# Autocorrelation attention, masked mixing, linear layer, then an int8-quantized product

A Trainium2 kernel in raw Bass, and a series of changes to it. Each change is traced through the code, then its result is given.

Thirty-two batches are handled as 16 pairs of 64 channels, so a pair fills 128 partitions. For each pair, PE transforms the rows and forms autocorrelations, ACT and DVE turn the six largest lags into `x1`, and PE then multiplies `x1` with the converted masks (`difference`) and with the weights (`linear`), each weight and `x1` value split into high and low F32R parts. The result `h2` is transposed, its absolute maxima go column by column into `amax_cols`, and a second loop over the pairs quantizes it and multiplies it with integer weights. The engines run separate programs, with a prologue for the first pairs, and hand data over by counting semaphores. Many tiles share bytes through `over`, for example the weight stages on `sign` and `xs0`.

## The inputs

The reference program's inputs, by name, type and shape:

~~~text
x: float32 [32, 64, 1024]
itok_B_0_15: int32 [32]
condB_coeff: float32 [32]
mask_Bx4096x4096_ik1: int32 [32, 1024, 1024]
L0_cond_weights: float32 [16, 64, 64]
L0_cond2_W: float32 [1024, 1024]
L0_cond2_b: float32 [1024]
L0_ffn_w_int: int8 [1024, 1024]
L0_ffn_w_scale: float32 []
L0_ffn_bias: float32 [1024]
~~~

## The kernel

This version passes the check below. Parts that the changes do not touch are left out, as marked.

~~~python
from contextlib import ExitStack
import numpy as np
import concourse.bass as bass
from concourse import mybir
F32 = mybir.dt.float32
F32R = mybir.dt.float32r
BF16 = mybir.dt.bfloat16
I32 = mybir.dt.int32
I8 = mybir.dt.int8
U32 = mybir.dt.uint32
ALU = mybir.AluOpType
ACT = mybir.ActivationFunctionType
AX = mybir.AxisListType
P = 128
B, C, L = 32, 64, 1024
PAIRS = B * C // P
HALF = L // 2
KC = L // P
QT = L // 4
TAU = QT + 2
TOPK = 6
NCOND = 16
MAGIC = 12582912.0
NB = 4
RING = 3 * NB
KEPT = PAIRS - 2
DVE_CONV, ACT_CONV = 5, 3
def transform_tables():
# ... lines 29 to 44 left out
    return (fwd.astype(np.float32), inv.transpose(1, 0, 2).copy().astype(np.float32), alt.astype(np.float32),
            np.eye(P, dtype=np.float32))
def wait(eng, sem, value):
    if not isinstance(value, int) or value > 0:
        eng.wait_ge(sem, value)
def adaln_attn_ffn(nc, x_in, itok, coeff, mask, cond_w, w2t, b2, wqt, w_scale, bias, t_fwd, t_inv, t_alt, t_eye, out):
    x_rows = x_in.rearrange("(n a) c t -> n (a c) t", a=2)
    out_rows = out.rearrange("(n a) c t -> n (a c) t", a=2)
    mask_units = mask.rearrange("b (u k p) o -> b u p k o", k=2, p=P)
    x1_dram = nc.dram_tensor("x1_scratch", (PAIRS, P, L), F32, kind="Internal").ap()
    h2_dram = nc.dram_tensor("h2_scratch", (PAIRS, P, KC, P), F32, kind="Internal").ap()
    with ExitStack() as ctx:
        place = {}
        def sb(name, shape, dt):
            place[name] = -(-nc.sbuf_base // 32) * 32
            return ctx.enter_context(nc.sbuf_tensor(name, shape, dt))
        def over(earlier, name, shape, dt):
            return nc.alloc_sbuf_tensor_at(name, shape, dt, offset=place[earlier])
        def ps(name, shape):
            return ctx.enter_context(nc.psum_tensor(name, shape, F32))
        def sem(name):
            return ctx.enter_context(nc.semaphore(name))
# ... lines 67 to 80 left out
        fold_sum = sb("fold_sum", [P, 2, QT], F32)
        yt_hi, yt_lo = sb("yt_hi", [P, KC, P], F32R), sb("yt_lo", [P, KC, P], F32R)
        pt_hi, pt_lo = yt_hi[:, 0:4, :], yt_lo[:, 0:4, :]
        sq = sb("sq", [P, L], F32)
        ce = sb("ce", [P, TAU], F32)
        corr = sb("corr", [P, L], F32)
        top = sb("top", [P, 8], F32)
        neg_top = sb("neg_top", [P, 1], F32)
        expo = sb("expo", [P, 8], F32)
        exp_sum = sb("exp_sum", [P, 1], F32)
        off_top = sb("off_top", [P, 1], F32)
        need = sb("need", [P, 1], F32)
        flag = sb("flag", [1, 1], I32)
        prob = sb("prob", [P, 8], F32)
        lag = sb("lag", [P, 8], U32)
        bit_u = sb("bit_u", [P, 10, 8], U32)
        bit = sb("bit", [P, 10, 8], F32)
        bit_not = sb("bit_not", [P, 10, 8], F32)
        amax_cols = sb("amax_cols", [P, PAIRS], F32)
        xs = [sb(f"xs{q}", [P, KC, 4, C], F32R) for q in range(2)]
        xw = sb("xw", [P, KC, P], F32R)
        sign = sb("sign", [P, 4, L], F32R)
        h2 = sb("h2", [P, L], F32)
        h2t = sb("h2t", [P, KC, P], F32)
        att = ps("att", [P, 2, HALF])
        turn = [ps(f"turn{h}", [P, 4, P]) for h in range(2)]
        dif = ps("dif", [P, 2, HALF])
        lin = ps("lin", [P, 2, HALF])
        w_words = over("yt_hi", "w_words", [P, KC, L // 4], I32)
        w_i8 = w_words[:].bitcast(I8)
        w_bf = over("fwd_hi", "w_bf", [P, KC, L], BF16)
        back = over("mask_i", "back", [P, RING, 2, L], F32)
        rnd = over("xs0", "rnd", [P, 2, L], F32)
        q8 = over("fold", "q8", [P, 2, KC, P], BF16)
        acc = over("corr", "acc", [P, 2, L], BF16)
        scaled = over("sq", "scaled", [P, 2, L], BF16)
        res = over("sign", "res", [P, NB, L], F32)
# ... lines 118 to 123 left out
        def slot(h, j, which):
            if isinstance(h, int):
                return back[:, (NB * h + j) % RING, which, :]
            return back[:, bass.ds(NB * h + j, 1), which, :].rearrange("p a t -> p (a t)")
        def h2_of(h, j):
            if isinstance(h, int) and NB * h + j >= KEPT:
                return (x[1][:], h2t[:].rearrange("p k r -> p (k r)"))[NB * h + j - KEPT]
            return slot(h, j, 0)
        def x1_of(h, j):
            if isinstance(h, int) and NB * h + j >= KEPT:
                return y[NB * h + j - KEPT][:]
            return slot(h, j, 1)
# ... lines 136 to 140 left out
        cond_in = sem("cond_in")
        mask_in = [sem(f"mask_in{u}") for u in range(4)]
        x1_stored = [sem("x1_stored0"), sem("x1_stored1")]
        h2_stored = sem("h2_stored")
        started = sem("started")
        y_mm, yt_mm, f_mm, pt_mm, corr_mm, flag_mm, xt_mm = map(
            sem, ["y_mm", "yt_mm", "f_mm", "pt_mm", "corr_mm", "flag_mm", "xt_mm"])
        sign_used, lin_mm, ht_mm = map(sem, ["sign_used", "lin_mm", "ht_mm"])
        y_sb, yt_hi_sb, sq_sb, pt_hi_sb, exp_sb, xt_hi_sb = map(
            sem, ["y_sb", "yt_hi_sb", "sq_sb", "pt_hi_sb", "exp_sb", "xt_hi_sb"])
        act_sign, dif_sb, ht_sb, table_hi_sb, w_hi_sb = map(
            sem, ["act_sign", "dif_sb", "ht_sb", "table_hi_sb", "w_hi_sb"])
        yt_lo_sb, power_sb, pt_lo_sb, ce_sb, corr_sb, top_sb = map(
            sem, ["yt_lo_sb", "power_sb", "pt_lo_sb", "ce_sb", "corr_sb", "top_sb"])
        small_sb, need_sb, flag_sb, x1_sb, xt_lo_sb = map(
            sem, ["small_sb", "need_sb", "flag_sb", "x1_sb", "xt_lo_sb"])
        dve_sign, s_sb, h2_sb, amax_sb, table_lo_sb, w_lo_sb, general, first_folds = map(
            sem, ["dve_sign", "s_sb", "h2_sb", "amax_sb", "table_lo_sb", "w_lo_sb", "general", "first_folds"])
        pool_const, fold1_sb, fold2_sb, mirror_sb, xw_sb = map(
            sem, ["pool_const", "fold1_sb", "fold2_sb", "mirror_sb", "xw_sb"])
        wq_in, scale_in = sem("wq_in"), sem("scale_in")
        h2_back = [sem(f"h2_back{i}") for i in range(NB)]
        x1_back = [sem(f"x1_back{i}") for i in range(NB)]
        stored = [sem(f"stored{i}") for i in range(NB)]
        wq_act, wq_dve, amax_all_sb, amax_row_sb, sc_sb, magic_set, scales = map(
            sem, ["wq_act", "wq_dve", "amax_all_sb", "amax_row_sb", "sc_sb", "magic_set", "scales"])
        low_sb, rnd_sb, q_sb, mm_done, acc_sb, scaled_sb, xb_sb, res_sb = map(
            sem, ["low_sb", "rnd_sb", "q_sb", "mm_done", "acc_sb", "scaled_sb", "xb_sb", "res_sb"])
        w_stage = [over("sign", "w_stage0", [P, 4, L], F32), over("xs0", "w_stage1", [P, 4, L], F32)]
        staged = [(fwd_hi[:, 0:4, :], fwd_lo[:, 0:4, :], h2[:], t_fwd[:, 0:4, :]),
                  (fwd_hi[:, 4:8, :], fwd_lo[:, 4:8, :], h2t[:].rearrange("p k r -> p (k r)"), t_fwd[:, 4:8, :]),
                  (inv_hi[:, 0:3, :], inv_lo[:, 0:3, :], corr[:, 0:3 * TAU], t_inv[:, 0:3, :]),
                  (inv_hi[:, 3:4, :], inv_lo[:, 3:4, :], ce[:], t_inv[:, 3:4, :])]
        block = ctx.enter_context(nc.Block())
        def snapped(eng, value):
            if not isinstance(value, int):
                eng.compute_val(value)
            return value
        def keep_apart(eng):
            eng.wait_ge(started, 1)
        def rows_of(b):
            return slice(C * b, C * b + C)
        def iterations(eng, body, last=1):
            body(0, 0)
            body(0, 1)
            with eng.Fori(1, PAIRS // 2 - last) as h:
                body(h, 0)
                body(h, 1)
            for h in range(PAIRS // 2 - last, PAIRS // 2):
                body(h, 0)
                body(h, 1)
        def turns(eng, body):
            for j in range(NB):
                body(0, j)
            with eng.Fori(1, PAIRS // NB - 1) as h:
                for j in range(NB):
                    body(h, j)
            for j in range(NB):
                body(PAIRS // NB - 1, j)
        def exists(pair):
            return not isinstance(pair, int) or 0 <= pair < PAIRS
        def kept(pair):
            return isinstance(pair, int) and pair >= KEPT
        DVE_OF = {0: [0], 1: [2], 2: [4], 3: [6, 7]}
        ACT_OF = {0: [1], 1: [3], 2: [5], 3: []}
        DVE_COUNT = {0: 1, 2: 2, 4: 3, 6: 4, 7: 5}
        ACT_COUNT = {1: 1, 3: 2, 5: 3}
        def wait_sign(eng, b, chunk):
            if chunk in DVE_COUNT:
                eng.wait_ge(dve_sign, b * DVE_CONV + DVE_COUNT[chunk])
            else:
                eng.wait_ge(act_sign, b * ACT_CONV + ACT_COUNT[chunk])
        def unit_of(p, s):
            return 2 * p + s // 4, s % 4
        @block.sync
        def _(sp):
            def load_x(pair, h, q):
                wait(sp, x1_sb, pair - 1)
                sp.dma_start(x[q][:], x_rows[pair]).then_inc(x_in[q], 16)
            def load_cond(pair):
                for b in range(2):
                    v = sp.value_load(tok[0:1, bass.ds(2 * pair + b, 1)], min_val=0, max_val=NCOND - 1)
                    if b == 0:
                        wait(sp, y_mm, pair)
                    sp.dma_start(cond[rows_of(b), rows_of(b)], cond_w[v]).then_inc(cond_in, 16)
            def load_mask(b, u):
                sp.dma_start(mask_i[:, 2 * u:2 * u + 2, :], mask_units[b, u]).then_inc(mask_in[u], 16)
            sp.dma_start(tok[:], itok.rearrange("(a n) -> a n", a=1)).then_inc(const_in, 16)
            sp.dma_start(x[0][:], x_rows[0]).then_inc(x_in[0], 16)
            sp.dma_start(eye[:], t_eye).then_inc(eye_in, 16)
            sp.wait_ge(const_in, 16)
            sp.wait_ge(pool_const, 2)
# ... lines 233 to 239 left out
            sp.dma_start(alt[:], t_alt).then_inc(const_in, 16)
            sp.dma_start(coef[:], coeff.rearrange("(a n) -> a n", a=1).broadcast_to([P, B])).then_inc(const_in, 16)
            sp.dma_start(bias2[:], b2).then_inc(const_in, 16)
            sp.dma_start(w_stage[1][:], w2t[:, 4:8, :]).then_inc(w_in[1], 16)
# ... lines 244 to 298 left out
            def store(h, j):
                pair = NB * h + j
                sp.wait_ge(res_sb, pair + 1)
                sp.dma_start(out_rows[pair], res[:, j, :]).then_inc(stored[j], 16)
# ... lines 303 to 318 left out
        def _(pe):
            def three(dst, l_hi, l_lo, r_hi, r_lo, start, stop):
                pe.matmul(dst, l_hi, r_hi, start=start, stop=False)
                pe.matmul(dst, l_hi, r_lo, start=False, stop=False)
                return pe.matmul(dst, l_lo, r_hi, start=False, stop=stop)
            def cond_y(m, h, q, dst=att):
                pe.wait_ge(x_in[q], 16 * h + 16)
                pe.wait_ge(cond_in, 32 * m + 32)
                if not isinstance(m, int) or m > 2:
                    pe.wait_ge(sq_sb, m)
                for n in range(2):
                    mm = pe.matmul(dst[:, n, :], cond[:], x[q][:, n * HALF:(n + 1) * HALF], start=True, stop=True)
                mm.then_inc(y_mm, 1)
            def transpose_y(m, waits):
                wait(pe, fold2_sb, m)
                srcs = [(fold_sum, 0), (fold, 0), (fold, 1), (fold_sum, 1)]
                for half in range(2):
                    for s, v in waits(half):
                        wait(pe, s, v)
                    for c in range(4):
                        buf, i = srcs[2 * half + c // 2]
                        mm = pe.transpose(turn[half][:, c, :], buf[:, i, (c % 2) * P:(c % 2 + 1) * P], eye[:])
                    mm.then_inc(yt_mm, 1)
            def transform(m, dst=att, sets=range(4)):
                pe.wait_ge(yt_hi_sb, 2 * m + 2)
                pe.wait_ge(yt_lo_sb, 2 * m + 2)
                for i in sets:
                    bank, col = i % 2, i // 2
                    for c in range(2):
                        k = 2 * i + c
                        mm = three(dst[:, bank, col * QT:(col + 1) * QT], yt_hi[:, k, :], yt_lo[:, k, :],
                                   fwd_hi[:, k, :], fwd_lo[:, k, :], c == 0, c == 1)
                if 3 in sets:
                    mm.then_inc(f_mm, 1)
            def transpose_power(n, y_evac):
                pe.wait_ge(power_sb, n + 1)
                wait(pe, y_sb, y_evac)
                for c, at in enumerate([0, P, 2 * QT, 2 * QT + P]):
                    mm = pe.transpose(att[:, 0, c * P:(c + 1) * P], sq[:, at:at + P], eye[:])
                mm.then_inc(pt_mm, 1)
            def correlation(n):
                pe.wait_ge(pt_hi_sb, n + 1)
                pe.wait_ge(pt_lo_sb, n + 1)
                for i in range(2):
                    for c in range(2):
                        k = 2 * i + c
                        mm = three(att[:, i, 0:TAU], pt_hi[:, k, :], pt_lo[:, k, :],
                                   inv_hi[:, k, :], inv_lo[:, k, :], c == 0, c == 1)
                mm.then_inc(corr_mm, 1)
            def count_needed(n):
                pe.wait_ge(need_sb, n + 1)
                pe.matmul(att[0:1, 0, 0:1], need[:], ones[:], start=True, stop=True).then_inc(flag_mm, 1)
            def transpose_x1(n, q, after):
                pe.wait_ge(x1_sb, n + 1)
                for half in range(2):
                    wait(pe, yt_lo_sb, after + half + 1)
                    for c in range(4):
                        k = 4 * half + c
                        mm = pe.transpose(turn[half][:, c, :], y[q][:, k * P:(k + 1) * P], eye[:])
                    mm.then_inc(xt_mm, 1)
            def difference(p, q, s):
                b, u = unit_of(p, s)
                par = s // 4
                if u == 0:
                    wait(pe, s_sb, b)
                if s == 0:
                    pe.wait_ge(xt_hi_sb, 2 * p + 2)
                    pe.wait_ge(xt_lo_sb, 2 * p + 2)
                for c in (2 * u, 2 * u + 1):
                    wait_sign(pe, b, c)
                    lhs = xs[q][:, c, 2 * par:2 * par + 2, :].rearrange("p a r -> p (a r)")
                    for n in range(2):
                        mm = pe.matmul(dif[:, n, :], lhs, sign[:, c % 4, n * HALF:(n + 1) * HALF],
                                       start=(c == 0), stop=(c == KC - 1))
                    mm.then_inc(sign_used, 1)
            def linear(p, q, k):
                if k == 0:
                    wait(pe, h2_sb, p)
                    if isinstance(p, int) and p == 0:
                        pe.wait_ge(sq_sb, 2)
                        pe.wait_ge(w_hi_sb, KC)
                        pe.wait_ge(w_lo_sb, KC)
                if k % 4 == 0:
                    pe.wait_ge(xw_sb, 2 * p + k // 4 + 1)
                lo = xs[q][:, k, 1:3, :].rearrange("p a r -> p (a r)")
                for n in range(2):
                    cols = slice(n * HALF, (n + 1) * HALF)
                    mm = three(lin[:, n, :], xw[:, k, :], lo, w_hi[:, k, cols], w_lo[:, k, cols],
                               k == 0, k == KC - 1)
                if k == KC - 1:
                    mm.then_inc(lin_mm, 1)
            def transpose_h2(o):
                pe.wait_ge(h2_sb, o + 1)
                for half in range(2):
                    pe.wait_ge(xt_lo_sb, 2 * o + 2 + half + 1 if exists(o + 1) and not isinstance(o, int) else
                               min(2 * o + 2 + half + 1, 2 * PAIRS))
                    for c in range(4):
                        k = 4 * half + c
                        mm = pe.transpose(turn[half][:, c, :], h2[:, k * P:(k + 1) * P], eye[:])
                    mm.then_inc(ht_mm, 1)
            cond_y(0, 0, 0)
            pe.wait_ge(eye_in, 16)
            pe.wait_ge(first_folds, 6)
            transpose_y(0, lambda half: [])
            pe.wait_ge(table_hi_sb, 2)
            pe.wait_ge(table_lo_sb, 2)
            transform(0)
            cond_y(1, 0, 1, lin)
            transpose_power(0, 0)
            pe.wait_ge(table_hi_sb, 4)
            pe.wait_ge(table_lo_sb, 4)
            correlation(0)
            transpose_y(1, lambda half: [(yt_lo_sb, half + 1)])
            transform(1, lin, [0, 1])
            count_needed(0)
            transform(1, lin, [2, 3])
            transpose_x1(0, 0, 2)
            def linear_at(p, q, s):
                chunks = {1: [0], 2: [1], 3: [2], 4: [3], 5: [4], 6: [5], 7: [6, 7]}
                if isinstance(p, int) and p == PAIRS - 1:
                    chunks = {1: [0, 1], 2: [2, 3], 3: [4, 5], 4: [6, 7]}
                for k in chunks.get(s, []):
                    linear(p, q, k)
            def body(h, q):
                p = 2 * h + q
                m, n, o = p + 2, p + 1, p - 1
                if isinstance(p, int) and p == 0:
                    difference(p, q, 0)
                    difference(p, q, 1)
                    cond_y(m, h + 1, q)
                    transpose_power(n, m + 1)
                else:
                    if exists(m):
                        cond_y(m, h + 1, q)
                    difference(p, q, 0)
                    if exists(n):
# ... lines 455 to 471 left out
                difference(p, q, 4)
                if exists(n):
                    count_needed(n)
                difference(p, q, 5)
                linear_at(p, q, 5)
                difference(p, q, 6)
                linear_at(p, q, 6)
                if exists(n):
                    if exists(m):
                        transpose_x1(n, 1 - q, 2 * m)
                    else:
                        pe.wait_ge(ht_sb, p)
                        transpose_x1(n, 1 - q, 0)
                if exists(m):
                    transform(m)
                difference(p, q, 7)
                linear_at(p, q, 7)
            iterations(pe, body)
            transpose_h2(PAIRS - 1)
            pe.wait_ge(wq_dve, 5)
            pe.wait_ge(wq_act, 3)
            def product(h, j):
                pair = NB * h + j
                pe.wait_ge(q_sb, pair + 1)
                wait(pe, acc_sb, pair - 1)
                for n in range(2):
                    for k in range(KC):
                        mm = pe.matmul(prod[j % 2][:, n, :], q8[:, j % 2, k, :], w_bf[:, k, n * HALF:(n + 1) * HALF],
                                       start=(k == 0), stop=(k == KC - 1))
                mm.then_inc(mm_done, 1)
            turns(pe, product)
        @block.scalar
        def _(act):
            def evac_y(m, h, q, src=att):
                act.wait_ge(y_mm, m + 1)
                wait(act, x1_stored[q], 16 * h)
                nc.scalar.activation(y[q][:].rearrange("p (n c) -> p n c", n=2), src[:], ACT.Copy).then_inc(y_sb, 1)
            def yt_high(m):
                for half in range(2):
                    act.wait_ge(yt_mm, 2 * m + half + 1)
                    nc.scalar.activation(yt_hi[:, 4 * half:4 * half + 4, :], turn[half][:], ACT.Copy)\
                        .then_inc(yt_hi_sb, 1)
            def squares(m, src=att):
                act.wait_ge(f_mm, m + 1)
                wait(act, x1_sb, m)
                nc.scalar.activation(sq[:].rearrange("p (n c) -> p n c", n=2), src[:], ACT.Square).then_inc(sq_sb, 1)
            def power_high(n):
                act.wait_ge(pt_mm, n + 1)
                nc.scalar.activation(pt_hi, att[:, 0, :].rearrange("p (c r) -> p c r", c=4), ACT.Copy)\
                    .then_inc(pt_hi_sb, 1)
            def exponentials(n):
                act.wait_ge(top_sb, 2 * n + 2)
                nc.scalar.activation(expo[:, 0:TOPK], top[:, 0:TOPK], ACT.Exp, bias=neg_top[:, 0:1],
                                     accum_out=exp_sum[:, 0:1]).then_inc(exp_sb, 1)
            def xt_high(n, q):
                for half in range(2):
                    act.wait_ge(xt_mm, 2 * n + half + 1)
                    nc.scalar.activation(xs[q][:, 4 * half:4 * half + 4, 0:4:3, :],
                                         turn[half][:].rearrange("p k (a r) -> p k a r", a=2), ACT.Copy)\
                        .then_inc(xt_hi_sb, 1)
            def convert(p, s):
                b, u = unit_of(p, s)
                if isinstance(b, int) and b >= B:
                    return
                for c in ACT_OF[u]:
                    act.wait_ge(mask_in[u], 16 * b + 16)
                    wait(act, sign_used, KC * b + c - 3)
                    nc.scalar.activation(sign[:, c % 4, :], mask_i[:, c, :], ACT.Copy, scale=2.0, bias=-1.0)\
                        .then_inc(act_sign, 1)
            def scaled_other_part(b, par, before):
                act.wait_ge(sign_used, KC * b + KC)
                wait(act, ht_mm, before)
                nc.scalar.activation(h2[rows_of(par), :].rearrange("p (n c) -> p n c", n=2), dif[rows_of(1 - par)],
                                     ACT.Copy, scale=coef[rows_of(1 - par), bass.ds(b, 1)]).then_inc(dif_sb, 1)
            def evac_h2(o):
                wait(act, h2_stored, 16 * min(o, KEPT) if isinstance(o, int) else 16 * o)
                wait(act, amax_sb, o)
                dst = h2t
                if isinstance(o, int) and o == KEPT:
                    act.wait_ge(x1_sb, PAIRS)
                    dst = x[1][:].rearrange("p (k r) -> p k r", k=KC)
                for half in range(2):
                    act.wait_ge(ht_mm, 2 * o + half + 1)
                    for c in range(4):
                        k = 4 * half + c
                        ins = nc.scalar.activation(dst[:, k, :], turn[half][:, c, :], ACT.Identity,
                                                   bias=bias2[:, k:k + 1])
                ins.then_inc(ht_sb, 1)
            def table_high(i):
                hi, _, stage, _ = staged[i]
                act.wait_ge(table_in[i], 16)
                nc.scalar.activation(hi.rearrange("p k o -> p (k o)"), stage, ACT.Copy).then_inc(table_hi_sb, 1)
            def integer_weights(p, k):
                if isinstance(p, int) and p == PAIRS - 1:
                    act.wait_ge(wq_in, 16)
                    nc.scalar.activation(w_bf[:, k, :], w_i8[:, k, :], ACT.Copy).then_inc(wq_act, 1)
            def weights_high(k):
                act.wait_ge(w_in[k // 4], 16)
                nc.scalar.activation(w_hi[:, k, :], w_stage[k // 4][:, k % 4, :], ACT.Copy).then_inc(w_hi_sb, 1)
            evac_y(0, 0, 0)
            for i in range(4):
# ... lines 573 to 606 left out
                convert(p, 4)
                integer_weights(p, 5)
                scaled_other_part(2 * p, 0, 2 * p)
                convert(p, 5)
                integer_weights(p, 6)
                if exists(n):
                    exponentials(n)
                if exists(m):
                    yt_high(m)
                convert(p, 6)
                integer_weights(p, 7)
                convert(p, 7)
                if exists(n):
                    xt_high(n, 1 - q)
                convert(p, 8)
                if exists(m):
                    squares(m)
            iterations(act, body)
            scaled_other_part(2 * PAIRS - 1, 1, 2 * PAIRS - 2)
            evac_h2(PAIRS - 1)
            act.wait_ge(scales, 1)
            act.wait_ge(magic_set, 1)
            def round_h2(h, j):
                pair = NB * h + j
                if not kept(pair):
                    act.wait_ge(h2_back[j], 16 * h + 16)
                wait(act, q_sb, pair - 1)
                nc.scalar.activation(rnd[:, j % 2, :], h2_of(h, j), ACT.Identity, bias=magic[:, 0:1],
                                     scale=inv_scale[:, 0:1]).then_inc(rnd_sb, 1)
            def evac(pair, j):
                act.wait_ge(mm_done, pair + 1)
                wait(act, scaled_sb, pair - 1)
                nc.scalar.activation(acc[:, j % 2, :].rearrange("p (n c) -> p n c", n=2), prod[j % 2][:], ACT.Copy)\
                    .then_inc(acc_sb, 1)
            def turn_of(h, j):
                round_h2(h, j)
                if isinstance(h, int) and h == 0 and j < 2:
                    return
                evac(NB * h + j - 2, (j - 2) % NB)
# ... lines 646 to 649 left out
        def _(dve):
            def yt_low(m):
                for half in range(2):
                    dve.wait_ge(yt_hi_sb, 2 * m + half + 1)
                    ks = slice(4 * half, 4 * half + 4)
                    nc.vector.tensor_tensor(yt_lo[:, ks, :], turn[half][:], yt_hi[:, ks, :].bitcast(F32),
                                            ALU.subtract).then_inc(yt_lo_sb, 1)
            def power(n):
                dve.wait_ge(sq_sb, n + 1)
                nc.vector.tensor_tensor(sq[:, 1:QT], sq[:, 1:QT], sq[:, QT:2 * QT - 1], ALU.add)
                nc.vector.tensor_tensor(sq[:, 2 * QT:3 * QT], sq[:, 2 * QT:3 * QT], sq[:, 3 * QT:4 * QT], ALU.add)\
                    .then_inc(power_sb, 1)
            def power_low(n):
                dve.wait_ge(pt_hi_sb, n + 1)
                nc.vector.tensor_tensor(pt_lo, att[:, 0, :].rearrange("p (c r) -> p c r", c=4),
                                        pt_hi.bitcast(F32), ALU.subtract).then_inc(pt_lo_sb, 1)
            def correlations(n):
                dve.wait_ge(corr_mm, n + 1)
                nc.vector.scalar_tensor_tensor(out=ce[:], in0=alt[:], scalar=sq[:, 2 * QT - 1:2 * QT],
                                               in1=att[:, 0, 0:TAU], op0=ALU.mult, op1=ALU.add).then_inc(ce_sb, 1)
                dve.wait_ge(ce_sb, n + 1)
                nc.vector.tensor_tensor(corr[:, 0:QT + 1], ce[:, 0:QT + 1], att[:, 1, 0:QT + 1], ALU.add)
                nc.vector.tensor_tensor(corr[:, HALF:HALF + QT + 1], ce[:, 0:QT + 1], att[:, 1, 0:QT + 1],
                                        ALU.subtract).then_inc(corr_sb, 1)
            def top_values(n):
                made = snapped(dve, n + 1)
                keep_apart(dve)
                dve.wait_ge(mirror_sb, made)
                nc.vector.max(top[:], corr[:]).then_inc(top_sb, 1)
                dve.wait_ge(top_sb, 2 * n + 1)
                nc.vector.tensor_scalar(neg_top[:], top[:, 0:1], -1.0, None, ALU.mult).then_inc(top_sb, 1)
            def needed(n):
                nc.vector.tensor_tensor(off_top[:], top[:, 0:1], corr[:, 0:1], ALU.is_gt).then_inc(small_sb, 1)
                dve.wait_ge(small_sb, n + 1)
                dve.wait_ge(exp_sb, n + 1)
                nc.vector.scalar_tensor_tensor(out=need[:], in0=expo[:, 1:2], scalar=0.0, in1=off_top[:],
                                               op0=ALU.is_gt, op1=ALU.add).then_inc(need_sb, 1)
            def shifted_rows(q):
                done = [0]
                def step(ins):
                    done[0] += 1
                    ins.then_inc(general, 1)
                    return done[0]
                step(nc.vector.max_index(lag[:], top[:], corr[:]))
# ... lines 694 to 704 left out
                with dve.Fori(0, TOPK) as i:
                    src = y[q]
                    for j in range(10):
# ... lines 708 to 712 left out
                        for to, fr in ((slice(0, L - d), slice(d, L)), (slice(L - d, L), slice(0, d))):
                            nc.vector.scalar_tensor_tensor(out=dst[:, to], in0=src[:, fr],
                                                           scalar=bit[:, j, bass.ds(i, 1)], in1=dst[:, to],
                                                           op0=ALU.mult, op1=ALU.add).then_inc(general, 1)
                        src = dst
                    dve.wait_ge(general, per * i + base + 30)
                    nc.vector.scalar_tensor_tensor(out=x[q][:], in0=src[:], scalar=prob[:, bass.ds(i, 1)],
                                                   in1=x[q][:], op0=ALU.mult, op1=ALU.add).then_inc(general, 1)
                dve.wait_ge(general, per * TOPK + base)
                nc.vector.tensor_copy(y[q][:], x[q][:]).then_inc(general, 1)
                dve.wait_ge(general, per * TOPK + base + 1)
                dve.sem_clear(general)
            def make_x1(n, q):
                dve.wait_ge(flag_mm, n + 1)
                nc.vector.tensor_copy(flag[:], att[0:1, 0, 0:1]).then_inc(flag_sb, 1)
                made = snapped(dve, n + 1)
                keep_apart(dve)
# ... lines 730 to 733 left out
                with dve.Else():
                    nc.vector.tensor_tensor(y[q][:], x[q][:], y[q][:], ALU.add).then_inc(general, 1)
                    dve.wait_ge(general, 1)
                    dve.sem_clear(general)
                dve.nop().then_inc(x1_sb, 1)
            def xt_low(n, q):
                for half in range(2):
                    dve.wait_ge(xt_hi_sb, 2 * n + half + 1)
                    ks = slice(4 * half, 4 * half + 4)
                    nc.vector.tensor_tensor(xs[q][:, ks, 1:3, :],
                                            turn[half][:].rearrange("p k (a r) -> p k a r", a=2),
                                            xs[q][:, ks, 0:4:3, :].bitcast(F32), ALU.subtract).then_inc(xt_lo_sb, 1)
            def convert(p, s):
                b, u = unit_of(p, s)
                if isinstance(b, int) and b >= B:
                    return
                for c in DVE_OF[u]:
                    dve.wait_ge(mask_in[u], 16 * b + 16)
                    wait(dve, sign_used, KC * b + c - 3)
                    nc.vector.tensor_scalar(sign[:, c % 4, :], mask_i[:, c, :], 2.0, -1.0, ALU.mult, ALU.add)\
                        .then_inc(dve_sign, 1)
            def both_parts(b, par):
                dve.wait_ge(dif_sb, b + 1)
                r = rows_of(par)
                part = h2[r, :].rearrange("p (n c) -> p n c", n=2)
                nc.vector.scalar_tensor_tensor(out=part, in0=dif[r], scalar=coef[r, bass.ds(b, 1)], in1=part,
                                               op0=ALU.mult, op1=ALU.add).then_inc(s_sb, 1)
            def add_linear(o):
                dve.wait_ge(s_sb, 2 * o + 2)
                dve.wait_ge(lin_mm, o + 1)
                nc.vector.tensor_tensor(h2[:].rearrange("p (n c) -> p n c", n=2), lin[:],
                                        h2[:].rearrange("p (n c) -> p n c", n=2), ALU.add).then_inc(h2_sb, 1)
            def abs_max(o):
                dve.wait_ge(ht_sb, o + 1)
                src = x[1][:] if isinstance(o, int) and o == KEPT else h2t[:].rearrange("p k r -> p (k r)")
                nc.vector.tensor_reduce(amax_cols[:, bass.ds(o, 1)], src, AX.X,
                                        ALU.max, apply_absolute_value=True).then_inc(amax_sb, 1)
            def table_low(i):
                hi, lo, stage, _ = staged[i]
                dve.wait_ge(table_hi_sb, i + 1)
                nc.vector.tensor_tensor(lo.rearrange("p k o -> p (k o)"), stage,
                                        hi.rearrange("p k o -> p (k o)").bitcast(F32), ALU.subtract)\
                    .then_inc(table_lo_sb, 1)
            def integer_weights(p, k):
                if isinstance(p, int) and p == PAIRS - 1:
                    dve.wait_ge(wq_in, 16)
                    nc.vector.tensor_copy(w_bf[:, k, :], w_i8[:, k, :]).then_inc(wq_dve, 1)
            def weights_low(k):
                dve.wait_ge(w_hi_sb, k + 1)
                nc.vector.tensor_tensor(w_lo[:, k, :], w_stage[k // 4][:, k % 4, :], w_hi[:, k, :].bitcast(F32),
                                        ALU.subtract).then_inc(w_lo_sb, 1)
            dve.wait_ge(y_sb, 1)
            first, last = y[0][:, 0:HALF], y[0][:, L - 1:HALF - 1:-1]
            nc.vector.tensor_tensor(fold[:, 0, :], first, last, ALU.add).then_inc(first_folds, 1)
            nc.vector.tensor_tensor(fold[:, 1, :], first, last, ALU.subtract).then_inc(first_folds, 1)
            for i in range(2):
                dve.wait_ge(first_folds, 1 + i)
                first, last = fold[:, i, 0:QT], fold[:, i, HALF - 1:QT - 1:-1]
                nc.vector.tensor_tensor(fold_sum[:, i, :], first, last, ALU.add).then_inc(first_folds, 1)
            for i in range(2):
                dve.wait_ge(first_folds, 3 + i)
                first, last = fold[:, i, 0:QT], fold[:, i, HALF - 1:QT - 1:-1]
                nc.vector.tensor_tensor(first, first, last, ALU.subtract).then_inc(first_folds, 1)
            table_low(0)
            table_low(1)
            yt_low(0)
            table_low(2)
            table_low(3)
            power(0)
            power_low(0)
# ... lines 804 to 841 left out
                    top_values(n)
                both_parts(2 * p, 0)
                if exists(o):
                    abs_max(o)
                if exists(n):
                    needed(n)
                if exists(m):
                    yt_low(m)
                convert(p, 6)
                integer_weights(p, 3)
                if exists(n):
                    make_x1(n, 1 - q)
                convert(p, 7)
                integer_weights(p, 4)
                if exists(n):
                    xt_low(n, 1 - q)
                convert(p, 8)
            iterations(dve, body)
            both_parts(2 * PAIRS - 1, 1)
            add_linear(PAIRS - 1)
            abs_max(PAIRS - 1)
            dve.wait_ge(amax_sb, PAIRS)
            nc.vector.tensor_reduce(amax[:], amax_cols[:], AX.X, ALU.max).then_inc(amax_row_sb, 1)
            dve.wait_ge(amax_all_sb, 1)
            nc.vector.tensor_scalar(zero[:], amax_all[:], 0.0, None, ALU.is_equal)
            nc.vector.tensor_scalar(quot[:], amax_all[:], 1.0 / 127.0, None, ALU.mult).then_inc(sc_sb, 1)
            dve.wait_ge(sc_sb, 1)
            nc.vector.scalar_tensor_tensor(out=rest[:], in0=quot[:], scalar=-128.0, in1=amax_all[:],
                                           op0=ALU.mult, op1=ALU.add).then_inc(sc_sb, 1)
            dve.wait_ge(sc_sb, 2)
            nc.vector.tensor_tensor(rest[:], rest[:], quot[:], ALU.add).then_inc(sc_sb, 1)
            dve.wait_ge(sc_sb, 3)
            nc.vector.scalar_tensor_tensor(out=quot[:], in0=rest[:], scalar=1.0 / 127.0, in1=quot[:],
                                           op0=ALU.mult, op1=ALU.add).then_inc(sc_sb, 1)
            dve.wait_ge(sc_sb, 4)
            nc.vector.tensor_tensor(xsc[:], quot[:], zero[:], ALU.add).then_inc(sc_sb, 1)
            dve.wait_ge(sc_sb, 5)
            nc.vector.reciprocal(inv_scale[:], xsc[:])
            dve.wait_ge(scale_in, 32)
            nc.vector.tensor_tensor(both[:], xsc[:], wsc[:], ALU.mult).then_inc(sc_sb, 1)
            dve.wait_ge(sc_sb, 6)
            nc.vector.tensor_copy(both32[:], both[:]).then_inc(scales, 1)
            dve.wait_ge(scales, 1)
            def quantize(h, j):
                pair = NB * h + j
                dve.wait_ge(rnd_sb, pair + 1)
                wait(dve, mm_done, pair - 1)
                nc.vector.tensor_scalar(rnd[:, j % 2, :], rnd[:, j % 2, :], MAGIC + 127.0, MAGIC - 127.0,
                                        ALU.min, ALU.max).then_inc(low_sb, 1)
                dve.wait_ge(low_sb, pair + 1)
                nc.vector.tensor_scalar(q8[:, j % 2].rearrange("p k r -> p (k r)"), rnd[:, j % 2, :], MAGIC, None,
                                        ALU.subtract).then_inc(q_sb, 1)
            def finish(h, j, pair):
# ... lines 895 to 900 left out
                wait(dve, stored[j], 16 * h)
                nc.vector.tensor_tensor(res[:, j, :], scaled[:, j % 2, :], x1_of(h, j), ALU.add).then_inc(res_sb, 1)
            def turn_of(h, j):
                quantize(h, j)
                if isinstance(h, int) and h == 0 and j < 2:
                    return
                finish(h if j >= 2 else h - 1, (j - 2) % NB, NB * h + j - 2)
# ... lines 908 to 911 left out
        def _(pool):
# ... lines 913 to 916 left out
            def folds(m, q):
                pool.wait_ge(y_sb, m + 1)
                wait(pool, yt_mm, 2 * m)
                first, last = y[q][:, 0:HALF], y[q][:, L - 1:HALF - 1:-1]
                nc.gpsimd.tensor_tensor(fold[:, 0, :], first, last, ALU.add).then_inc(fold1_sb, 1)
                nc.gpsimd.tensor_tensor(fold[:, 1, :], first, last, ALU.subtract).then_inc(fold1_sb, 1)
                for i in range(2):
                    pool.wait_ge(fold1_sb, 4 * m - 2 + i)
                    first, last = fold[:, i, 0:QT], fold[:, i, HALF - 1:QT - 1:-1]
                    nc.gpsimd.tensor_tensor(fold_sum[:, i, :], first, last, ALU.add).then_inc(fold1_sb, 1)
                pool.wait_ge(fold1_sb, 4 * m)
                for i in range(2):
                    first, last = fold[:, i, 0:QT], fold[:, i, HALF - 1:QT - 1:-1]
                    ins = nc.gpsimd.tensor_tensor(first, first, last, ALU.subtract)
                ins.then_inc(fold2_sb, 1)
            def mirror(n):
                made = snapped(pool, n + 1)
                keep_apart(pool)
                pool.wait_ge(corr_sb, made)
                nc.gpsimd.tensor_copy(corr[:, QT + 1:HALF], corr[:, L - QT - 1:HALF:-1])
                nc.gpsimd.tensor_copy(corr[:, L - QT + 1:L], corr[:, QT - 1:0:-1]).then_inc(mirror_sb, 1)
# ... lines 938 to 948 left out
            def body(h, q):
                p = 2 * h + q
                side_by_side(p, q)
                if exists(p + 2):
                    folds(p + 2, q)
                if exists(p + 1):
                    mirror(p + 1)
# ... lines 956 to 959 left out
            def add_bias(h, j):
                pair = NB * h + j
                if not kept(pair):
                    pool.wait_ge(x1_back[j], 16 * h + 16)
                nc.gpsimd.tensor_tensor(x1_of(h, j), x1_of(h, j), bias_row[:], ALU.add).then_inc(xb_sb, 1)
            turns(pool, add_bias)
def kernel(x, itok_B_0_15, condB_coeff, mask_Bx4096x4096_ik1, L0_cond_weights, L0_cond2_W, L0_cond2_b,
# ... lines 967 to 970 left out
    def rows_to_partitions(a):
        return np.ascontiguousarray(a.reshape(KC, P, L).transpose(1, 0, 2))
# ... lines 973 to 986 left out
    args = [nc.dram_tensor(f"in_{k}", a.shape, mybir.dt.from_np(a.dtype), kind="ExternalInput").ap()
            for k, a in arrays.items()]
    out = nc.dram_tensor("out", (B, C, L), F32, kind="ExternalOutput").ap()
# ... lines 990 to 993 left out
~~~

## The check

Each version is built for the chip and then run in the instruction-level simulator with its race detector on. The run must end, and the outputs must be finite and agree with the reference within bounds. A version can fail by a data race (a PSUM bank conflict among them), a semaphore race, a deadlock, NaN or inf, wrong values, a read of memory that it has not written, or a refusal by the build. The simulator fills memory that was never written with NaN and refuses most reads of bytes that still belong to an earlier tile.

## Change 1, to the kernel above

~~~diff
--- before.py
+++ after.py
@@ -96,7 +96,7 @@
         bit_u = sb("bit_u", [P, 10, 8], U32)
         bit = sb("bit", [P, 10, 8], F32)
         bit_not = sb("bit_not", [P, 10, 8], F32)
-        amax_cols = sb("amax_cols", [P, PAIRS], F32)
+        amax_cols = sb("amax_cols", [P, PAIRS + 1], F32)
         xs = [sb(f"xs{q}", [P, KC, 4, C], F32R) for q in range(2)]
         xw = sb("xw", [P, KC, P], F32R)
         sign = sb("sign", [P, 4, L], F32R)
~~~

The change makes `amax_cols` one column wider, `PAIRS + 1` in place of `PAIRS`, and edits nothing else. Two things are to be checked: whether every column that the final `tensor_reduce` over `amax_cols[:]` reads has been written, and whether the tensors allocated after it, with the `over` tiles placed on `xs0` and `sign`, still cover the bytes they are meant to cover.

`abs_max(o)` writes `amax_cols[:, bass.ds(o, 1)]`, one column of 4 bytes per partition, and adds 1 to `amax_sb`. Inside the body it is guarded by `exists(o)`, and the last call is `abs_max(PAIRS - 1)`, so o runs from 0 to 15. The wait `dve.wait_ge(amax_sb, PAIRS)` therefore stands for 16 columns, bytes 0 to 63. Column 16 is an index that the [P, PAIRS] tile of the kernel above did not have.

The next line reduces `amax_cols[:]`, which is now 17 columns, bytes 0 to 67. The count that releases it accounts for 64 of those bytes. Column 16 keeps the fill of memory that was never written.

As for the layout, `place[name]` is taken from `nc.sbuf_base` at each `sb` call and `over` reads it back, so tiles on `xs0` and `sign` move with them. `w_stage[1]`, 16,384 bytes, still spans `xs0` and `xs1`, 8,192 each.

The final `tensor_reduce` reads unwritten memory; on a chip, leftover bytes would enter the scale.

Verdict: it reads memory that it has not written, or goes out of bounds.

Result: the version read memory that it had not written, or went out of bounds.

~~~text
RuntimeError: Attempt to read data for sbuf tensor amax_cols (id: 43) accessed memory that's partially uninitialized
~~~

## Change 2, to the kernel above

~~~diff
--- before.py
+++ after.py
@@ -156,6 +156,7 @@
             sem, ["small_sb", "need_sb", "flag_sb", "x1_sb", "xt_lo_sb"])
         dve_sign, s_sb, h2_sb, amax_sb, table_lo_sb, w_lo_sb, general, first_folds = map(
             sem, ["dve_sign", "s_sb", "h2_sb", "amax_sb", "table_lo_sb", "w_lo_sb", "general", "first_folds"])
+        warm_sb = sem("warm_sb")
         pool_const, fold1_sb, fold2_sb, mirror_sb, xw_sb = map(
             sem, ["pool_const", "fold1_sb", "fold2_sb", "mirror_sb", "xw_sb"])
         wq_in, scale_in = sem("wq_in"), sem("scale_in")
@@ -167,6 +168,7 @@
         low_sb, rnd_sb, q_sb, mm_done, acc_sb, scaled_sb, xb_sb, res_sb = map(
             sem, ["low_sb", "rnd_sb", "q_sb", "mm_done", "acc_sb", "scaled_sb", "xb_sb", "res_sb"])
         w_stage = [over("sign", "w_stage0", [P, 4, L], F32), over("xs0", "w_stage1", [P, 4, L], F32)]
+        warm = over("xw", "warm", [P, HALF], BF16)
         staged = [(fwd_hi[:, 0:4, :], fwd_lo[:, 0:4, :], h2[:], t_fwd[:, 0:4, :]),
                   (fwd_hi[:, 4:8, :], fwd_lo[:, 4:8, :], h2t[:].rearrange("p k r -> p (k r)"), t_fwd[:, 4:8, :]),
                   (inv_hi[:, 0:3, :], inv_lo[:, 0:3, :], corr[:, 0:3 * TAU], t_inv[:, 0:3, :]),
@@ -416,15 +418,23 @@
                         k = 4 * half + c
                         mm = pe.transpose(turn[half][:, c, :], h2[:, k * P:(k + 1) * P], eye[:])
                     mm.then_inc(ht_mm, 1)
+            def keep_warm(count, idle=warm[:]):
+                for _ in range(count):
+                    pe.matmul(dif[:, 0, :], idle[:, 0:P], idle, start=True, stop=True)
+            pe.wait_ge(warm_sb, 1)
+            keep_warm(14)
             cond_y(0, 0, 0)
+            keep_warm(10)
             pe.wait_ge(eye_in, 16)
             pe.wait_ge(first_folds, 6)
             transpose_y(0, lambda half: [])
+            keep_warm(4)
             pe.wait_ge(table_hi_sb, 2)
             pe.wait_ge(table_lo_sb, 2)
             transform(0)
             cond_y(1, 0, 1, lin)
             transpose_power(0, 0)
+            keep_warm(4)
             pe.wait_ge(table_hi_sb, 4)
             pe.wait_ge(table_lo_sb, 4)
             correlation(0)
@@ -782,6 +792,7 @@
                 dve.wait_ge(w_hi_sb, k + 1)
                 nc.vector.tensor_tensor(w_lo[:, k, :], w_stage[k // 4][:, k % 4, :], w_hi[:, k, :].bitcast(F32),
                                         ALU.subtract).then_inc(w_lo_sb, 1)
+            nc.vector.memset(warm[:], 1.0).then_inc(warm_sb, 1)
             dve.wait_ge(y_sb, 1)
             first, last = y[0][:, 0:HALF], y[0][:, L - 1:HALF - 1:-1]
             nc.vector.tensor_tensor(fold[:, 0, :], first, last, ALU.add).then_inc(first_folds, 1)
~~~

The change adds a BF16 tile `warm` over the bytes of `xw`, a DVE memset signalled by `warm_sb`, and `keep_warm` matmuls into `dif[:, 0, :]` at points of the PE prologue before `correlation(0)`. Two things are to be checked: whether the last read of `warm` is ordered before gpsimd first writes `xw`, and whether `difference` starts afresh over whatever `keep_warm` left in `dif`.

`warm` takes 1,024 of the 4,096 bytes that `xw` has in a partition. DVE's memset raises `warm_sb`, and PE waits for it before 14 + 10 + 4 + 4 = 32 matmuls. All stand before `correlation(0)`, hence before `transpose_x1(0, 0, 2)`, whose transposes raise `xt_mm` to 1 and 2. The Trainium skill's page "TensorE: Matmul & The Clock Gate" says that matmuls complete in program order and that a transpose is a matmul, so `xt_mm` at 1 puts all 32 reads in the past. `xt_high` waits for it before writing the high parts of `xs[0]`. In `linear`, `xw` is the high factor beside `lo`, so gpsimd fills it from those parts. That copy is race-free in the kernel above, so it follows `xt_high` and every read of `warm`.

`keep_warm` writes bank `dif[:, 0, :]` on 128 partitions. `difference(0, 0, 0)` starts with `start=(c == 0)` true for both banks, again on 128 partitions and 512 columns, so it overwrites what was left. `scaled_other_part` reads `dif` only after `sign_used` reaches 8.

Verdict: it passes the check.

Result: the version passed the check.

## Change 3, on top of change 2

~~~diff
--- before.py
+++ after.py
@@ -428,7 +428,6 @@
             pe.wait_ge(eye_in, 16)
             pe.wait_ge(first_folds, 6)
             transpose_y(0, lambda half: [])
-            keep_warm(4)
             pe.wait_ge(table_hi_sb, 2)
             pe.wait_ge(table_lo_sb, 2)
             transform(0)
@@ -438,11 +437,17 @@
             pe.wait_ge(table_hi_sb, 4)
             pe.wait_ge(table_lo_sb, 4)
             correlation(0)
+            keep_warm(8)
             transpose_y(1, lambda half: [(yt_lo_sb, half + 1)])
+            keep_warm(4)
             transform(1, lin, [0, 1])
+            keep_warm(3)
             count_needed(0)
             transform(1, lin, [2, 3])
+            keep_warm(3)
             transpose_x1(0, 0, 2)
+            pe.wait_ge(w_hi_sb, 1)
+            keep_warm(5, w_hi[:, 0, 0:HALF])
             def linear_at(p, q, s):
                 chunks = {1: [0], 2: [1], 3: [2], 4: [3], 5: [4], 6: [5], 7: [6, 7]}
                 if isinstance(p, int) and p == PAIRS - 1:
~~~

The change drops one `keep_warm` call after the first `transpose_y` and adds calls from `correlation(0)` to the end of the PE prologue, the last reading `w_hi` after a wait on `w_hi_sb`. Two things are to be checked: whether `w_hi_sb` can reach 1 without later PE work, and whether all reads of `warm` are ordered before gpsimd writes `xw`.

`weights_low(k)` reads `w_hi[:, k, :]` after `w_hi_sb` reaches `k + 1`, so increment 1 belongs to `weights_high(0)`. Its source `w_stage[0][:, 0, :]` shares the bytes of `sign[:, 0, :]`, which DVE's `convert(0, 0)` overwrites to raise `dve_sign` to 1. In the version it starts from, PE goes from `transpose_x1(0, 0, 2)` straight to `difference(0, 0, 0)`, whose first matmul waits for that `dve_sign`. There chunk 0 is read and `w_hi_sb` is at 1 with no PE work beyond those transposes. The new wait stands at the same point, so it is met.

The reads of `warm` number 14 + 10 + 4 + 8 + 4 + 3 + 3 = 46, all issued before `transpose_x1(0, 0, 2)`; the five behind it read `w_hi`. Matmuls, transposes included, complete in program order (the Trainium skill, "TensorE: Matmul & The Clock Gate"), so `xt_mm` at 1 means all 46 are done. `xt_high` waits for that count before writing the high parts of `xs[0]`. `xw` is the high factor in `linear`, filled by gpsimd from those parts, so its write comes later.

Verdict: it passes the check.

Result: the version passed the check.

## Change 4, to the kernel above

~~~diff
--- before.py
+++ after.py
@@ -96,7 +96,7 @@
         bit_u = sb("bit_u", [P, 10, 8], U32)
         bit = sb("bit", [P, 10, 8], F32)
         bit_not = sb("bit_not", [P, 10, 8], F32)
-        amax_cols = sb("amax_cols", [P, PAIRS], F32)
+        amax_cols = sb("amax_cols", [P, PAIRS + 1], F32)
         xs = [sb(f"xs{q}", [P, KC, 4, C], F32R) for q in range(2)]
         xw = sb("xw", [P, KC, P], F32R)
         sign = sb("sign", [P, 4, L], F32R)
@@ -156,6 +156,8 @@
             sem, ["small_sb", "need_sb", "flag_sb", "x1_sb", "xt_lo_sb"])
         dve_sign, s_sb, h2_sb, amax_sb, table_lo_sb, w_lo_sb, general, first_folds = map(
             sem, ["dve_sign", "s_sb", "h2_sb", "amax_sb", "table_lo_sb", "w_lo_sb", "general", "first_folds"])
+        warm_sb = sem("warm_sb")
+        last_part_sb, last_h2_sb, last_evac_sb = map(sem, ["last_part_sb", "last_h2_sb", "last_evac_sb"])
         pool_const, fold1_sb, fold2_sb, mirror_sb, xw_sb = map(
             sem, ["pool_const", "fold1_sb", "fold2_sb", "mirror_sb", "xw_sb"])
         wq_in, scale_in = sem("wq_in"), sem("scale_in")
@@ -167,6 +169,7 @@
         low_sb, rnd_sb, q_sb, mm_done, acc_sb, scaled_sb, xb_sb, res_sb = map(
             sem, ["low_sb", "rnd_sb", "q_sb", "mm_done", "acc_sb", "scaled_sb", "xb_sb", "res_sb"])
         w_stage = [over("sign", "w_stage0", [P, 4, L], F32), over("xs0", "w_stage1", [P, 4, L], F32)]
+        warm = over("xw", "warm", [P, HALF], BF16)
         staged = [(fwd_hi[:, 0:4, :], fwd_lo[:, 0:4, :], h2[:], t_fwd[:, 0:4, :]),
                   (fwd_hi[:, 4:8, :], fwd_lo[:, 4:8, :], h2t[:].rearrange("p k r -> p (k r)"), t_fwd[:, 4:8, :]),
                   (inv_hi[:, 0:3, :], inv_lo[:, 0:3, :], corr[:, 0:3 * TAU], t_inv[:, 0:3, :]),
@@ -416,15 +419,23 @@
                         k = 4 * half + c
                         mm = pe.transpose(turn[half][:, c, :], h2[:, k * P:(k + 1) * P], eye[:])
                     mm.then_inc(ht_mm, 1)
+            def keep_warm(count, idle=warm[:], dst=dif):
+                for _ in range(count):
+                    pe.matmul(dst[:, 0, :], idle[:, 0:P], idle, start=True, stop=True)
+            pe.wait_ge(warm_sb, 1)
+            keep_warm(12)
             cond_y(0, 0, 0)
+            keep_warm(6)
             pe.wait_ge(eye_in, 16)
             pe.wait_ge(first_folds, 6)
             transpose_y(0, lambda half: [])
+            keep_warm(3)
             pe.wait_ge(table_hi_sb, 2)
             pe.wait_ge(table_lo_sb, 2)
             transform(0)
             cond_y(1, 0, 1, lin)
             transpose_power(0, 0)
+            keep_warm(3)
             pe.wait_ge(table_hi_sb, 4)
             pe.wait_ge(table_lo_sb, 4)
             correlation(0)
@@ -487,7 +498,15 @@
                 difference(p, q, 7)
                 linear_at(p, q, 7)
             iterations(pe, body)
-            transpose_h2(PAIRS - 1)
+            pe.wait_ge(wq_dve, 1)
+            keep_warm(8, w_bf[:, 0, 0:HALF], att)
+            for half in range(2):
+                pe.wait_ge(last_h2_sb, 2 * half + 2)
+                for c in range(4):
+                    k = 4 * half + c
+                    mm = pe.transpose(turn[half][:, c, :], h2[:, k * P:(k + 1) * P], eye[:])
+                mm.then_inc(ht_mm, 1)
+            keep_warm(20, w_bf[:, 0, 0:HALF], att)
             pe.wait_ge(wq_dve, 5)
             pe.wait_ge(wq_act, 3)
             def product(h, j):
@@ -622,8 +641,17 @@
                 if exists(m):
                     squares(m)
             iterations(act, body)
-            scaled_other_part(2 * PAIRS - 1, 1, 2 * PAIRS - 2)
-            evac_h2(PAIRS - 1)
+            act.wait_ge(sign_used, KC * B)
+            act.wait_ge(ht_mm, 2 * PAIRS - 2)
+            for n in range(2):
+                nc.scalar.activation(h2[C:P, n * HALF:(n + 1) * HALF], dif[0:C, n, :], ACT.Copy,
+                                     scale=coef[0:C, B - 1:B]).then_inc(last_part_sb, 1)
+            act.wait_ge(h2_stored, 16 * KEPT)
+            act.wait_ge(amax_sb, PAIRS - 1)
+            act.wait_ge(ht_mm, 2 * PAIRS - 1)
+            for k in range(4):
+                ins = nc.scalar.activation(h2t[:, k, :], turn[0][:, k, :], ACT.Identity, bias=bias2[:, k:k + 1])
+            ins.then_inc(last_evac_sb, 1)
             act.wait_ge(scales, 1)
             act.wait_ge(magic_set, 1)
             def round_h2(h, j):
@@ -782,6 +810,7 @@
                 dve.wait_ge(w_hi_sb, k + 1)
                 nc.vector.tensor_tensor(w_lo[:, k, :], w_stage[k // 4][:, k % 4, :], w_hi[:, k, :].bitcast(F32),
                                         ALU.subtract).then_inc(w_lo_sb, 1)
+            nc.vector.memset(warm[:], 1.0).then_inc(warm_sb, 1)
             dve.wait_ge(y_sb, 1)
             first, last = y[0][:, 0:HALF], y[0][:, L - 1:HALF - 1:-1]
             nc.vector.tensor_tensor(fold[:, 0, :], first, last, ALU.add).then_inc(first_folds, 1)
@@ -857,10 +886,28 @@
                     xt_low(n, 1 - q)
                 convert(p, 8)
             iterations(dve, body)
-            both_parts(2 * PAIRS - 1, 1)
-            add_linear(PAIRS - 1)
-            abs_max(PAIRS - 1)
-            dve.wait_ge(amax_sb, PAIRS)
+            dve.wait_ge(lin_mm, PAIRS)
+            for n in range(2):
+                cols = slice(n * HALF, (n + 1) * HALF)
+                dve.wait_ge(last_part_sb, n + 1)
+                nc.vector.scalar_tensor_tensor(out=h2[C:P, cols], in0=dif[C:P, n, :], scalar=coef[C:P, B - 1:B],
+                                               in1=h2[C:P, cols], op0=ALU.mult, op1=ALU.add).then_inc(last_h2_sb, 1)
+                dve.wait_ge(last_h2_sb, 2 * n + 1)
+                nc.vector.tensor_tensor(h2[:, cols], lin[:, n, :], h2[:, cols], ALU.add).then_inc(last_h2_sb, 1)
+            dve.wait_ge(h2_stored, 16 * KEPT)
+            dve.wait_ge(ht_mm, 2 * PAIRS)
+            for k in range(4, KC):
+                nc.vector.tensor_scalar(h2t[:, k, :], turn[1][:, k - 4, :], bias2[:, k:k + 1], None, ALU.add)\
+                    .then_inc(last_h2_sb, 1)
+            for half in range(2):
+                if half == 0:
+                    dve.wait_ge(last_evac_sb, 1)
+                else:
+                    dve.wait_ge(last_h2_sb, 8)
+                nc.vector.tensor_reduce(amax_cols[:, PAIRS - 1 + half:PAIRS + half],
+                                        h2t[:, 4 * half:4 * half + 4, :].rearrange("p k r -> p (k r)"), AX.X,
+                                        ALU.max, apply_absolute_value=True).then_inc(amax_sb, 1)
+            dve.wait_ge(amax_sb, PAIRS + 1)
             nc.vector.tensor_reduce(amax[:], amax_cols[:], AX.X, ALU.max).then_inc(amax_row_sb, 1)
             dve.wait_ge(amax_all_sb, 1)
             nc.vector.tensor_scalar(zero[:], amax_all[:], 0.0, None, ALU.is_equal)
~~~

The change adds `keep_warm` matmuls on `warm` and `w_bf`, and splits the last pair's `h2`, transpose, evacuation and maximum into halves across PE, ACT and DVE, widening `amax_cols`. Two things are to be checked: whether each half of `h2` is complete on all partitions when `last_h2_sb` releases its transposes, and whether the `amax_sb` count of `PAIRS + 1` implies every `amax_cols` column is written.

ACT passes `sign_used` at KC * B = 256, raised by `difference(15, 1, 7)`, and `ht_mm` at 30, so `dif` is final and pair 14's transposes have read `h2`. It writes rows 64 to 127, 512 columns per n, raising `last_part_sb` to 1 and 2. DVE adds its own `dif` part there (`last_h2_sb` 2n + 1), waits for it, and adds `lin` over all 128 rows (2n + 2). Rows 0 to 63 come from `both_parts(2 * p, 0)` with `s_sb` 31. `difference(15, 1, 4)` waits for that count, so `sign_used` 256 and `last_part_sb` lie behind it. PE's wait for `2 * half + 2` thus releases exactly the 512 finished columns that its four transposes read.

In the body `abs_max(o)` writes columns 0 to 14, one increment each. The two halves write columns 15 and 16 and bring `amax_sb` to 17. The first waits for `last_evac_sb`, raised by ACT's fourth activation; the second waits for `last_h2_sb` 4 + 4 = 8. ACT itself needs `h2_stored` 224, as `evac_h2` did, `amax_sb` 15 and `ht_mm` 31, none of which waits for the two maxima. Seventeen counts cover 17 columns.

Verdict: it passes the check.

Result: the version passed the check.

## Change 5, on top of change 4

~~~diff
--- before.py
+++ after.py
@@ -429,21 +429,25 @@
             pe.wait_ge(eye_in, 16)
             pe.wait_ge(first_folds, 6)
             transpose_y(0, lambda half: [])
-            keep_warm(3)
             pe.wait_ge(table_hi_sb, 2)
             pe.wait_ge(table_lo_sb, 2)
             transform(0)
             cond_y(1, 0, 1, lin)
             transpose_power(0, 0)
-            keep_warm(3)
             pe.wait_ge(table_hi_sb, 4)
             pe.wait_ge(table_lo_sb, 4)
             correlation(0)
+            keep_warm(6)
             transpose_y(1, lambda half: [(yt_lo_sb, half + 1)])
+            keep_warm(4)
             transform(1, lin, [0, 1])
+            keep_warm(3)
             count_needed(0)
             transform(1, lin, [2, 3])
+            keep_warm(3)
             transpose_x1(0, 0, 2)
+            pe.wait_ge(w_hi_sb, 1)
+            keep_warm(5, w_hi[:, 0, 0:HALF])
             def linear_at(p, q, s):
                 chunks = {1: [0], 2: [1], 3: [2], 4: [3], 5: [4], 6: [5], 7: [6, 7]}
                 if isinstance(p, int) and p == PAIRS - 1:
~~~

The change removes two `keep_warm` calls early in the PE prologue and adds calls from `correlation(0)` onward, the last using `w_hi[:, 0, 0:HALF]` after a wait on `w_hi_sb`. Two things are to be checked: whether every matmul reading `warm` precedes the gpsimd write of `xw`, and whether `w_hi_sb` at 1 can be reached at that point and covers the columns read.

PE issues 12 + 6 + 6 + 4 + 3 + 3 = 34 matmuls on `warm`, the last three just ahead of `transpose_x1(0, 0, 2)`. That call's transposes raise `xt_mm` to 1 and 2. By the Trainium skill's page "TensorE: Matmul & The Clock Gate", a transpose is a matmul and matmuls complete in program order, so `xt_mm` at 1 closes all 34 reads. `xt_high` waits for it before it writes the high parts of `xs[0]`, and gpsimd builds `xw`, the high factor of `linear`, from those. Its write comes after every read of `warm`.

`weights_low(k)` uses chunk k once `w_hi_sb` is `k + 1`, so count 1 is `weights_high(0)`, which writes `w_hi[:, 0, :]`, 1,024 columns; the five matmuls read 512 of them. Its stage occupies `sign[:, 0, :]`, and DVE overwrites those bytes before `dve_sign` becomes 1. `difference(0, 0, 0)`, PE's next work after `transpose_x1` in the version it starts from, waits for that `dve_sign`. So `w_hi_sb` reaches 1 while PE stands just behind `transpose_x1`, which is where the new wait is.

Verdict: it passes the check.

Result: the version passed the check.
